# A change to a kernel

A Trainium2 kernel in raw Bass. Each change is traced through the code before it is run; then its result is given, and at the end why.

## The inputs

From the reference program:

~~~python
kernel_name = 'mk_gnn_preln_d4_gnn_r16_0a44e4'
~~~

The reference program's inputs, by name, type and shape:

~~~text
x: float32 [6250, 128]
src: int32 [200000]
dst: int32 [200000]
edge_type_8: int32 [200000]
edge_weight1: float32 [200000, 1]
L0_gnn_W: float32 [128, 256]
L0_gnn_b: float32 [128]
L1_gnn_W1: float32 [128, 128]
L1_gnn_b1: float32 [128]
L1_gnn_W2: float32 [128, 1]
L1_gnn_b2: float32 [1]
L1_gnn_W4: float32 [128, 128]
L1_gnn_b4: float32 [128]
L2_gnn_Wp: float32 [128, 128]
L2_gnn_bp: float32 [128]
L2_gnn_Wl: float32 [128, 128]
L2_gnn_bl: float32 [128]
L2_gnn_Wr: float32 [128, 128]
L3_gnn_weight: float32 [8, 128, 128]
L3_gnn_loop_weight: float32 [128, 128]
~~~

## The kernel

This version passes the check below. Parts that the changes do not touch are left out, as marked.

~~~python
import concourse.bass as bass
from concourse import mybir
from concourse.alu_op_type import AluOpType as ALU
from contextlib import ExitStack
import itertools
ACT = mybir.ActivationFunctionType
AXX = mybir.AxisListType.X
F32, I32, U32, BF16 = mybir.dt.float32, mybir.dt.int32, mybir.dt.uint32, mybir.dt.bfloat16
P = 128
TPG = 4
WIN = 64
CH = 4
NSLOT = 10
HP_SLOT = 7
HP_FIRST = 5
H3_SLOT = 5
NONE = 4
NONE_F = 3
PACK = 2
PACK_SHARE = 1168 / 1563
FIRST_SHARE = 1160 / 1563
LATE_TURN, LATE_ADD = 5, 3
BUNDLE = 128
PACKS3 = ((4, 36), (2, 76), (1, 148))
WIN3, SLOTS3, NQ3 = 2, 16, 3
HEAD_END, HEAD_WIN, HEAD_SPAN, HEAD_BATCH = 66, 16, 11, 4
SPAN = 108
MARGIN = 64
H3 = 3 * 128 + 4
MULTIPLY_STEP = 7
H_FIRST, H_VECTOR = 4, 4
KEYS3_TURNS = {3: "keys3_rows", 6: "keys3_spread", 9: "keys3_keys", 13: "keys3_total", 15: "keys3_outside"}
EARLY = 2
NQS = 3
NSR = 4
N_PREP = 17
WEIGHTS_ROUND, EDGES_ROUND = 4, 5
EPS_LN, EPS_NORM = 1e-5, 1e-12
class Sem:
    def __init__(self, handle):
        self.handle, self.value = handle, 0
    def up(self, by=1):
        self.value += by
        return self.value
def gnn_program(nc, ins, out):
    x_in = ins["x"]
    n_nodes, d = x_in.shape
# ... lines 48 to 50 left out
    nb = -(-n_nodes // P)
# ... lines 52 to 55 left out
    npt = int(PACK_SHARE * nt + 1e-6) // TPG * TPG
# ... lines 57 to 74 left out
    nt3 = PACKS3[-1][1]
# ... lines 76 to 117 left out
    with ExitStack() as ctx:
        def sb(name, shape, dt=F32):
            return ctx.enter_context(nc.sbuf_tensor(name, shape, dt))
        def sem(name):
            return Sem(ctx.enter_context(nc.semaphore(name)))
        def dram(name, shape, dt=F32):
            return nc.dram_tensor(name, shape, dt, kind="Internal").ap()
# ... lines 125 to 138 left out
        hp_words = TPG * (2 * P + 1)
        spare = sb("rows", [P, HP_FIRST * hp_words])
        assert NSLOT * TPG * P <= HP_FIRST * hp_words
        rows = spare[:, 0:NSLOT * TPG * P].rearrange("p (a b c) -> p a b c", b=TPG, c=P)
        h3_words = TPG * H3 // 2
# ... lines 144 to 177 left out
        pairs3 = third[:, at3 + nb * w3:at3 + (1 + NQ3) * nb * w3].rearrange("p (s k) -> p s k", s=NQ3)
        stage_rel = third[:, at3 + nb * w3:at3 + nb * w3 + 3 * n_rel * P].rearrange("p (s f) -> p s f", s=3)
        assert at3 + nb * w3 + 3 * n_rel * P <= nb * H3 // 2
        at3 += (1 + NQ3) * nb * w3
        srow3 = third[:, at3:at3 + NQ3 * P].rearrange("p (s r) -> p s r", s=NQ3)
        assert at3 + NQ3 * P <= nb * H3 // 2
        weights3 = acc[:, 1, :].rearrange("p (q c) -> p q c", c=SLOTS3 * n_rel)
        tmp_words = sb("tmp", [P, 4 * CH * P])
        tmp = tmp_words[:, :].rearrange("p (s b f) -> p s b f", s=4, f=P)
        srow = tmp_words[:, 0:NSR * P // 2].bitcast(BF16).rearrange("p (s r) -> p s r", r=P)
        src_row = tmp_words[:, NSR * P // 2:NSR * P // 2 + npt]
        n_key = (nb * wmax + 1) // 2 * 2
        iota_k = tmp_words[:, NSR * P // 2 + npt:NSR * P // 2 + npt + n_key // 2].bitcast(mybir.dt.int16)
        n_late = npt - npt0
        srow_late = tmp_words[:, 0:NSR * P // 2].bitcast(BF16).rearrange("p (s r) -> p s r", r=P)
        src_row_late = tmp_words[:, NSR * P // 2:NSR * P // 2 + n_late]
        at = NSR * P // 2 + n_late
        iota_late = tmp_words[:, at:at + n_key // 2].bitcast(mybir.dt.int16)
        pairs_late = tmp_words[:, at + n_key // 2:at + 3 * (n_key // 2)].bitcast(BF16).rearrange("p (s k) -> p s k", s=2)
        idx_late = tmp_words[:, at + n_key // 2:at + n_key // 2 + n_late].bitcast(U32)
        assert at + 3 * (n_key // 2) <= 4 * CH * P
        turned_words = sb("turned_words", [P, max(2 * CH * P + nt3, NQS * n_key // 2)])
        hT = turned_words[:, 0:2 * CH * P].rearrange("p (s e) -> p s e", s=2)
        hid = hT
        pairs = turned_words[:, 0:NQS * n_key // 2].bitcast(BF16).rearrange("p (s k) -> p s k", s=NQS)
        base_head = sb("base_head", [1, len(heads)], I32)
        sums_head = tmp_words[:, 0:2 * HEAD_BATCH * P].rearrange("p (s w) -> p s w", s=2)
        src_row3 = turned_words[:, 2 * CH * P:2 * CH * P + nt3]
        col_node3 = sb("col_node3", [SLOTS3, len(bundles3)])
        base3_int = sb("base3_int", [1, len(bundles3)], I32)
        n_inside3 = sb("n_inside3", [P, 1])
        outside3 = sb("outside3", [1, 1], I32)
        key = sb("key", [P, npt])
        key3 = key[:, 0:nth]
        rest0 = key[:, 0:2 * CH * P].rearrange("p (s b f) -> p s b f", s=2, f=P)
        wsum = sb("wsum", [BUNDLE, P + 2])
        gsum = sb("gsum", [P, P + 2])
        sum3 = wsum[:, 0:P]
        out3 = gsum[0:SLOTS3, 0:P]
        oneh = sb("oneh", [P, NONE_F, TPG, P])
        oneh_words = oneh[:, :, :, :].rearrange("p s t w -> p (s t w)")
        base_row = oneh_words[0:1, 0:ng]
        onehb = oneh_words[:, 0:NONE * TPG * P // 2].bitcast(BF16).rearrange("p (s t w) -> p s t w", s=NONE, w=P)
        onesb = sb("onesb", [P, P], BF16)
        zed = sb("zed", [P, 2, TPG])
        nmr = sb("nmr", [P, nb])
        gate = sb("gate", [P, 2, TPG])
        stats = sb("stats", [P, 2, CH, 6])
        mv = sb("mv", [P, nb, 2])
        std = sb("std", [P, nb])
        rstd = sb("rstd", [P, nb])
        indeg = sb("indeg", [P, nb])
        rdeg = sb("rdeg", [P, nb])
        sumw = sb("sumw", [P, nb])
        nrm = sb("nrm", [P, nb])
# ... lines 233 to 250 left out
        ps = [ctx.enter_context(nc.psum_tensor(f"ps{i}", [P, 512], F32)) for i in range(8)]
# ... lines 252 to 274 left out
        s_row = [sem(f"s_row{i}") for i in range(max(NSLOT, HP_SLOT))]
# ... lines 276 to 330 left out
        gen_sems = [{k: ctx.enter_context(nc.semaphore(f"g{layer}_{k}")) for k in
# ... lines 332 to 362 left out
        def bcast(v, m):
            return v[:, :].unsqueeze(1).to_broadcast([P, m, P])
        def rows_of(tab, c, m):
            return tab[c * P:(c + m) * P, :].rearrange("(b p) f -> p b f", p=P)
        plan = []
# ... lines 368 to 377 left out
        def take_bank():
            k = turn_at["first"] + turn_at["bank"] % turn_at["of"]
            while k in bank_held:
                assert len(bank_held) < 6
                turn_at["bank"] += 1
                k = turn_at["first"] + turn_at["bank"] % turn_at["of"]
            turn_at["bank"] += 1
            bank_held.add(k)
            return k, bank_free.get(k)
        def give_bank(k, sem, n):
            bank_held.remove(k)
            bank_free[k] = (sem, n)
        def node_up(count=1):
            return s_node.up(count)
        def x_up(c, count=1):
            x_now[c] = s_node.up(count)
            return x_now[c]
        def plan_turn(c, m, slot):
            tr, hT = s_tr.up(), s_hT.up()
            plan.append(("turn", dict(c=c, m=m, slot=slot, h=h_at[c], pst=pst_free.get(slot, 0), tr=tr,
                                      hT_free=hT_free.get(slot, 0), hT=hT)))
            pst_free[slot] = hT
            hT_at[c] = hT
            h_tr[c] = tr
        def plan_self_mm(layer, c, m, slot):
            k, free = take_bank()
            mm = s_mm.up()
            hT_free[slot] = mm
            plan.append(("self_mm", dict(layer=layer, c=c, m=m, slot=slot, hT=hT_at[c], bank=k, free=free, mm=mm)))
            return k, mm
# ... lines 408 to 423 left out
        def plan_split(layer, c, m, ready, slot=None):
# ... lines 425 to 440 left out
        def plan_splits(todo):
            parts = [plan_split(2, c, m, split_ready[c], k % 3) for k, (c, m) in enumerate(todo)]
            for k in range(len(parts) + 2):
                for j in (k, k - 1, k - 2):
                    if 0 <= j < len(parts):
                        next(parts[j])
                yield
# ... lines 448 to 450 left out
        def plan_affine(c, m):
            n_aff[c] = s_aff.up()
            plan.append(("ln_affine", dict(c=c, m=m, nmr=n_nmr[c], x=max(x_now[c], h_read.get(c, 0)), tr=h_tr[c],
                                           pack=h_pack["n"], store=list(h_kept))))
        def plan_stats(layer, i, c, m):
            plan.append(("ln_stats", dict(layer=layer, i=i, c=c, m=m, x=x_now.get(c, 0), stats=s_ln.up(), aggr=s_ln.up(),
                                          std=s_std.up())))
            std = s_std.value
            yield
            plan.append(("ln_scale", dict(c=c, m=m, std=std, recip=s_ln.up(), nmr=s_ln.up())))
            n_nmr[c] = s_ln.value
        def plan_pre(layer, i, c, m, early=False):
# ... lines 463 to 527 left out
        def plan_late_self(layer):
            for i, (c, m) in enumerate(chunks):
                slot = EARLY if layer == 1 else i % 2
                plan_turn(c, m, slot)
                yield
                k, mm = plan_self_mm(layer, c, m, slot)
                yield
                plan_self_add(layer, i, c, m, k, mm)
                yield
# ... lines 537 to 596 left out
        def plan_chunk(layer, i, c, m, added=0, gen=0, early=False):
            yield from plan_post(layer, i, c, m, added, gen)
            if layer < 3:
                yield from plan_pre(layer + 1, i, c, m, early)
        def rounds(chains):
            chains, running = list(chains), []
            while chains or running:
                if chains:
                    running.append(chains.pop(0))
                running = [r for r in running if next(r, "end") != "end"]
                yield
        def interleave(chains):
            for _ in rounds(chains):
                pass
        def plan_edges_in():
            plan.append(("edges_f32", dict(last=s_prep.up(4))))
            n_flt = s_prep.value
            yield
            for v in range(len(edge_maps)):
                for b0 in range(0, nr, CH):
                    k, free = take_bank()
                    turned_at, copied = s_prepT.up(), s_prep.up()
                    plan.append(("edges_turn", dict(v=v, b0=b0, m=min(CH, nr - b0), bank=k, free=free, flt=n_flt,
                                                    turned=turned_at, copied=copied)))
                    give_bank(k, s_prep, copied)
                    yield
# ... lines 623 to 654 left out
        slot_free = {slot: (s_park, s_park.value) for slot in range(H3_SLOT)}
        taken = set()
        n_scat_head = {}
        def plan_heads(rel):
            slot_free.clear()
            n_copy, n_put, tails = {}, {}, []
            plan.append(("heads_begin", dict(tabh=s_tabh.value, node=s_node.value)))
            def scatter(g, one, row):
                e = head_of[g]
                first, last = g == heads[e][0], g == heads[e][-1]
# ... lines 665 to 676 left out
            def finish(k):
                members = head_batches[k]
                n_rel_h[k] = s_hrel.up()
                bank = members[-1] % 3
                plan.append(("rels_h", dict(half=k % 2, n=len(members), bank=bank, copy=n_copy[members[-1]])))
                yield
                for j, e in enumerate(members):
                    plan.append(("add_h", dict(e=e, j=j, bank=bank, rel=n_rel_h[k], add=s_add.value)))
                    s_add.up()
                n_put[members[-1]] = s_add.value
            n_row, n_one = {}, {}
            for g in range(ng3, HEAD_END + 1):
                if g < HEAD_END:
                    n_row[g] = s_row[g % NSLOT].up(16 * tiles[g])
                    plan.append(("gather_h", dict(g=g, slot=g % NSLOT, free=slot_free.get(g % NSLOT))))
                    n_one[g] = s_one.up()
                    plan.append(("onehot_h", dict(g=g, scat=n_scat_head.get(g - NONE_F, 0))))
                next(rel, None)
                if g % 3:
                    next(rel, None)
                for tail in [t for t in tails]:
                    if next(tail, "end") == "end":
                        tails.remove(tail)
                if g > ng3:
                    scatter(g - 1, n_one[g - 1], n_row[g - 1])
            for tail in tails:
                for _ in tail:
# ... lines 704 to 706 left out
        def plan_edges(layer):
# ... lines 708 to 710 left out
                slot_free.clear()
            g0 = (npg0, 0, npg, HEAD_END)[layer]
            sums = 2 if layer < 2 else 1
            n_row, n_one, n_scat = {}, {}, {}
            if layer == 3:
                n_scat.update(n_scat_head)
                added_before = s_add.value
            n_bc, n_pw, n_oneT, n_expand, n_hid, n_z, n_gate = ({} for _ in range(7))
            def gather(g):
                if g in n_row:
                    return
                sl = g % slots
                n_row[g] = s_row[sl].up(16 * tiles[g])
                plan.append(("gather", dict(layer=layer, g=g, slot=sl, free=slot_free.get(sl))))
            def onehot(g):
                n_one[g] = s_one.up()
                plan.append(("onehot", dict(layer=layer, g=g, scat=n_scat.get(g - (NONE if layer in (0, 2) else NONE_F), 0),
                                            gate=n_gate.get(g, 0))))
            n_group, n_gturn, n_gadd = {}, {}, {}
            tails, far_tails = [], {}
            def scatter(g):
                v = g_bundle_of[g]
                n_scat[g] = s_scat.up()
                slot_free[g % slots] = (s_scat, n_scat[g])
                first, last = g == g_bundles[v][0], g == g_bundles[v][-1]
                banks = 3 if layer == 3 else 2
# ... lines 737 to 744 left out
            def finish_far(v, scat):
                st = dict(layer=layer, v=v, sums=sums, scat=scat, lo=s_glo.up(), free=n_gturn.get(v - 1, 0))
                if layer != 1:
                    st["mid"], st["hi"] = s_gev.up(), s_gev.up()
                plan.append(("far_out", st))
                n_gturn[v] = s_gturn.up()
                yield
                plan.append(("far_turn", st))
                yield
                plan.append(("far_add", dict(v=v, sums=sums, turn=n_gturn[v], add=s_add.value)))
                n_gadd[v] = s_add.up()
            def finish3(v, scat):
                yield
                plan.append(("far3_add", dict(v=v, scat=scat, add=s_add.value)))
                n_gadd[v] = s_add.up()
# ... lines 760 to 783 left out
            def plan_packs(t_lo, t_hi, nqs):
                n_cnt, n_pair, n_cev = {}, {}, {}
                lag, late = nqs - 1, layer == 1
                def compare(i):
                    n_pair[i] = s_pair.up()
                    plan.append(("pair", dict(i=i, w=width_of[i // PACK], count=n_cnt.get(i - nqs, 0), pair=n_pair[i], late=late)))
                def count(i):
                    k, start, stop = i // PACK, i % PACK == 0, i % PACK == PACK - 1
                    w, u = width_of[k], bundle_of[k]
# ... lines 793 to 832 left out
                def load(u):
                    plan.append(("load", dict(u=u, pack=n_pk.get(u - 2, 0), store=list(h_store))))
                    s_cld[u % 2].up(16)
# ... lines 836 to 903 left out
            def fetch_window(g):
                v = g_bundle_of[g]
                first = g == g_bundles[v][0]
                n_bc[g] = s_bc[g % 3].up(16)
                if first:
                    n_pw[v] = s_pw[v % 2].up(16)
                plan.append(("fetch_window", dict(g=g, v=v, first=first, oneT=n_oneT.get(g - 3, 0),
                                                  expand=n_expand.get(g_bundles[v - 2][-1], 0) if v > 1 else 0)))
            def onehot_t(g):
                n_oneT[g] = s_oneT.up()
                plan.append(("onehot_t", dict(g=g, bc=n_bc[g], expand=n_expand.get(g - 2, 0))))
            def expand(g):
                v = g_bundle_of[g]
                n_expand[g] = s_expand.up()
                plan.append(("expand", dict(g=g, v=v, oneT=n_oneT[g], pw=n_pw[v], hid=n_hid.get(g - 2, 0))))
            def hidden(g):
                n_hid[g] = s_hid.up()
                plan.append(("hidden", dict(g=g, slot=g % slots, expand=n_expand[g], row=n_row[g], diff=s_diff.up(),
                                            z=n_z.get(g - 2, 0))))
            def gates(g):
                n_z[g], n_gate[g] = s_z.up(), s_gate.up()
                plan.append(("gates", dict(g=g, hid=n_hid[g], z=n_z[g], gate=n_gate.get(g - 2, 0), one=n_one.get(g - 2, 0))))
# ... lines 926 to 1015 left out
        def plan_general(layer, sums, g0):
            plan.append(("general", dict(layer=layer, sums=sums, g0=g0, add=s_add.value, gen=s_gen.up(),
                                         tab=[s.value for s in s_tab])))
        for layer in range(4):
# ... lines 1020 to 1025 left out
                def relations():
                    for k in range(len(chains) + 1):
                        if k < len(chains):
                            next(chains[k])
                            yield k
                        if k:
                            for _ in chains[k - 1]:
                                yield k
                            yield k
                turn_at["first"], turn_at["of"] = 0, 3
                made = iter(chains)
                def some_h(count):
                    for chain in itertools.islice(made, count):
                        next(chain)
                def step_updates():
                    for chain in updates:
                        next(chain, None)
# ... lines 1043 to 1066 left out
        def outside_flag(eng, layer):
            flag = outside3 if layer == 3 else outside
            return eng.value_load(flag[0:1, 0:1], min_val=0, max_val=n_edges + (npt + nth) * P)
        def general_vector(e, layer, sums, lo, hi, in_packs):
            q = gen_sems[layer]
            idx = tables[layer][1]
            with e.Fori(lo, hi) as g:
# ... lines 1074 to 1090 left out
                if layer in (0, 2):
                    e.wait_ge(q["row"], (g + 1) * (16 * TPG))
                    e.tensor_tensor(out=gen_rows[layer], in0=gen_to[layer][:, :, P:2 * P], in1=gen_to[layer][:, :, 2 * P:3 * P],
                                    op=ALU.add)
# ... lines 1095 to 1097 left out
                if layer == 1:
                    e.wait_ge(q["row"], (g + 1) * (16 * TPG))
                    e.wait_ge(q["prow"], (g + 1) * (16 * TPG))
                    e.tensor_tensor(out=gen_pd, in0=gen_pd, in1=gen_rows[1][:, :, 0:P], op=ALU.subtract)
# ... lines 1102 to 1123 left out
        def general_gpsimd(e, layer):
            q = gen_sems[layer]
            table = tables[layer][0]
            with e.Fori(0, ng) as g:
                e.wait_ge(q["idx"], g + 1)
                e.sem_inc(q["seen"])
                for t in range(TPG):
                    e.indirect_dma_start(out=gen_to[layer][:, t, 0:table.shape[1]], out_offset=None, in_=table[:, :],
                                         in_offset=bass.IndirectOffsetOnAxis(ap=gen_idx[:, t:t + 1], axis=0)
                                         ).then_inc(q["row"], 16)
                for t in range(TPG if layer == 1 else 0):
                    e.indirect_dma_start(out=gen_pd[:, t, :], out_offset=None, in_=tab_pb[:, :],
                                         in_offset=bass.IndirectOffsetOnAxis(ap=gen_tgt[:, t:t + 1], axis=0)
                                         ).then_inc(q["prow"], 16)
        def general_scalar(e, layer):
            q = gen_sems[layer]
            with e.Fori(0, ng) as g:
                e.wait_ge(q["z"], g + 1)
                e.activation(gate[:, 0, :], zed[:, 0, :], ACT.Sigmoid, bias=b2[:, 0:1]).then_inc(q["gate"], 1)
        def general_tensor(e, layer, sums):
            q = gen_sems[layer]
            at = P if layer == 1 else 0
            with e.Fori(0, ng) as g:
                e.wait_ge(q["row"], (g + 1) * (16 * TPG))
                e.sem_inc(q["seen"])
                with e.Fori(0, nb) as b:
# ... lines 1150 to 1155 left out
        def sync_program(sp):
# ... lines 1157 to 1176 left out
            for kind, st in plan:
# ... lines 1178 to 1201 left out
                elif kind == "keys3":
                    sp.wait_ge(s_park.handle, s_park.value)
                    sp.wait_ge(s_count.handle, s_count.value)
                    sp.dma_start(tmp_words[:, 0:nt3].bitcast(U32), parked[0][:, 0:nt3]).then_inc(s_idx3.handle, 16)
                    sp.dma_start(idx_head, parked[0][:, nt3:nth]).then_inc(s_idxh.handle, 16)
                elif kind == "late":
# ... lines 1208 to 1272 left out
        def gpsimd_program(pool):
            pool.memset(ident[:, :], 0.0).then_inc(s_const.handle, 1)
            pool.memset(ones[:, :], 1.0).then_inc(s_const.handle, 1)
            pool.memset(onesb[:, :], 1.0).then_inc(s_const.handle, 1)
            pool.memset(eps_ln[:, :], EPS_LN).then_inc(s_const.handle, 1)
            pool.iota(iota_b[:, :], [[1, P]], base=0, channel_multiplier=0,
                      allow_small_or_imprecise_dtypes=True).then_inc(s_const.handle, 1)
            pool.iota(iota_p[:, :], [[1, 1]], base=0, channel_multiplier=1,
                      allow_small_or_imprecise_dtypes=True).then_inc(s_const.handle, 1)
            pool.iota(iota_k[:, :], [[1, n_key]], base=0, channel_multiplier=0).then_inc(s_const.handle, 1)
            pool.wait_ge(s_const.handle, n_const - 1)
            pool.affine_select(out=ident[:, :], in_=ident[:, :], compare_op=ALU.not_equal, fill=1.0,
                               base=0, pattern=[[-1, P]], channel_multiplier=1).then_inc(s_const.handle, 1)
            for kind, st in plan:
                if kind == "add_bias0":
                    c, m = st["c"], st["m"]
                    pool.wait_ge(s_h.handle, st["h"])
                    if c == 0:
                        pool.wait_ge(s_wgt.handle, n_wgt)
                    pool.tensor_tensor(out=x[:, c:c + m, :], in0=x[:, c:c + m, :], in1=bcast(bias0, m), op=ALU.add
                                       ).then_inc(s_bias0.handle, 1)
                elif kind == "rows":
                    gpsimd_rows(pool, st)
                elif kind == "windows":
                    pool.wait_ge(s_prep.handle, st["start"])
                elif kind == "edges_begin":
# ... lines 1299 to 1304 left out
                    elif st["layer"] == 3:
                        pool.wait_ge(s_late.handle, s_late.value)
                elif kind == "gather":
                    g = st["g"]
                    table, idx = tables[st["layer"]]
                    sl = st["slot"]
                    to = (rows_h3, rows_hp, rows_h3, rows_at)[st["layer"]][sl]
                    n = table.shape[1]
                    if st["free"]:
                        pool.wait_ge(st["free"][0].handle, st["free"][1])
                    for t in range(tiles[g]):
                        col = g * TPG + t
                        pool.indirect_dma_start(out=to[:, t, 0:n], out_offset=None, in_=table[:, :],
                                                in_offset=bass.IndirectOffsetOnAxis(ap=idx[:, col:col + 1], axis=0)
                                                ).then_inc(s_row[sl].handle, 16)
                elif kind == "heads_begin":
                    pool.wait_ge(s_tabh.handle, st["tabh"])
                elif kind == "gather_h":
                    g, sl = st["g"], st["slot"]
                    if st["free"]:
                        pool.wait_ge(st["free"][0].handle, st["free"][1])
                    for t in range(tiles[g]):
                        col = g * TPG + t
                        pool.indirect_dma_start(out=rows_at[sl][:, t, :], out_offset=None, in_=tab_pb[:, :],
                                                in_offset=bass.IndirectOffsetOnAxis(ap=idx_src[:, col:col + 1], axis=0)
                                                ).then_inc(s_row[sl].handle, 16)
                elif kind == "iota_late":
                    pool.wait_ge(s_node.handle, st["node"])
                    pool.iota(iota_late, [[1, n_key]], base=0, channel_multiplier=0).then_inc(s_iota_late.handle, 1)
                elif kind == "late":
                    pool.wait_ge(s_pack.handle, st["pack"])
                    pool.iota(iota3, [[1, nb * w3]], base=0, channel_multiplier=0,
                              allow_small_or_imprecise_dtypes=True).then_inc(s_iota3.handle, 1)
                elif kind == "post_mm" and st["layer"] == 0:
                    c, m = st["c"], st["m"]
                    pool.wait_ge(s_mm.handle, st["mm"])
# ... lines 1341 to 1349 left out
        def scalar_program(act):
# ... lines 1351 to 1355 left out
            for kind, st in plan:
# ... lines 1357 to 1383 left out
                elif kind == "ln_h":
# ... lines 1385 to 1388 left out
                    if st["x"]:
                        act.wait_ge(s_node.handle, max(st["x"], st["read"]))
                        act.wait_ge(s_tr.handle, st["tr"])
                        act.wait_ge(s_pack.handle, st["pack"])
# ... lines 1393 to 1465 left out
                elif kind == "evict":
# ... lines 1467 to 1472 left out
                    for bank, q0, q1, _, _, done in st["parts"]:
                        act.wait_ge(s_count.handle, done)
                        act.copy(to[:, q0:q1, place:place + w],
                                 ps[2 + bank][:, 0:(q1 - q0) * w].rearrange("p (q w) -> p q w", w=w)).then_inc(s_cev.handle, 1)
                elif kind == "pack_out":
                    width = st["width"]
# ... lines 1479 to 1500 left out
                elif kind == "far_out":
# ... lines 1502 to 1505 left out
                    at = 0 if st["layer"] == 1 else 2 * P
                    act.copy(gsum[:, 0:n_part], far_banks[st["v"] % 2][:, at:at + n_part]).then_inc(s_glo.handle, 1)
                elif kind == "heads_begin":
                    act.wait_ge(s_node.handle, st["node"])
                elif kind == "sum_h":
                    at = st["at"] * P
                    act.wait_ge(s_scat.handle, st["scat"])
                    if st["rel"]:
                        act.wait_ge(s_hrel.handle, st["rel"])
                    act.copy(sums_head[:, st["half"], at:at + P], far3_banks[st["bank"]][:, 0:P]).then_inc(s_hsum.handle, 1)
                elif kind == "gates":
                    g = st["g"]
# ... lines 1518 to 1534 left out
        def vector_program(dve):
# ... lines 1536 to 1540 left out
            for kind, st in plan:
# ... lines 1542 to 1627 left out
                    dve.tensor_copy(stage_rel[:, sl, half:2 * half], node_banks[st["bank"][1]][:, 0:half]
                                    ).then_inc(s_node.handle, 1)
                elif kind == "sums_out":
# ... lines 1631 to 1633 left out
                    dve.tensor_copy(to[:, c:c + m], node_banks[st["bank"]][:, 0:m]).then_inc(s_node.handle, 1)
                    if st["layer"] == 0:
                        dve.wait_ge(s_node.handle, st["node"])
                        dve.tensor_scalar(rdeg[:, c:c + m], indeg[:, c:c + m], 1.0, None, ALU.max).then_inc(s_node.handle, 1)
                        dve.wait_ge(s_node.handle, st["node"] + 1)
                        dve.reciprocal(rdeg[:, c:c + m], rdeg[:, c:c + m]).then_inc(s_node.handle, 1)
# ... lines 1640 to 1648 left out
                elif kind == "norm":
                    v = nrm[:, st["c"]:st["c"] + st["m"]]
                    dve.wait_ge(s_relu.handle, st["root"])
                    dve.tensor_scalar(v, v, EPS_NORM, None, ALU.max).then_inc(s_node.handle, 1)
                    dve.wait_ge(s_node.handle, st["low"])
                    dve.reciprocal(v, v).then_inc(s_node.handle, 1)
                elif kind == "add_normed":
                    c, m = st["c"], st["m"]
                    dve.wait_ge(s_node.handle, max(st["x"], st["scale"]))
                    for j in range(m):
                        last = dve.scalar_tensor_tensor(
# ... lines 1660 to 1730 left out
                    dve.tensor_tensor(out=a, in0=a, in1=far3_banks[st["bank"]][:, at:at + HEAD_WIN], op=ALU.add
                                      ).then_inc(s_add.handle, 1)
# ... lines 1733 to 1741 left out
                elif kind == "pair3":
                    i, slot = st["i"], st["i"] % NQ3
                    if st["count"]:
                        dve.wait_ge(s_count3.handle, st["count"])
                    if i == 0:
                        dve.wait_ge(s_iota3.handle, 1)
# ... lines 1748 to 1752 left out
                elif kind == "put3":
# ... lines 1754 to 1756 left out
                    dve.tensor_scalar(place[0:n, st["u"] % 2, 0:WIN], iota_b[0:n, 0:WIN], col_node3[0:n, st["u"]:st["u"] + 1], None,
                                      ALU.is_equal).then_inc(s_place3.handle, 1)
                elif kind == "add3":
                    u = st["u"]
# ... lines 1761 to 1784 left out
                    dve.wait_ge(s_scat.handle, st["scat"])
                    if st["add"]:
                        dve.wait_ge(s_add.handle, st["add"])
                    start = dve.value_load(base_bint[0:1, u:u + 1], min_val=0, max_val=npad - P)
                    a = acc[:, 0, bass.ds(start, P)]
                    dve.tensor_tensor(out=a, in0=a, in1=far3_banks[st["v"] % 3][:, 0:P], op=ALU.add).then_inc(s_add.handle, 1)
                elif kind == "pair":
                    i, w = st["i"], st["w"]
                    if st["count"]:
                        dve.wait_ge(s_count.handle, st["count"])
                    if not st["late"]:
                        dve.tensor_scalar(srow[:, i % NSR, :], iota_k[:, 0:P], src_row[:, i:i + 1], None, ALU.is_equal)
                        dve.tensor_scalar(pairs[:, i % NQS, 0:nb * w], iota_k[:, 0:nb * w], key[:, i:i + 1], None, ALU.is_equal
                                          ).then_inc(s_pair.handle, 1)
                    else:
                        dve.wait_ge(s_iota_late.handle, 1)
                        j = i - npt0
                        dve.tensor_scalar(srow_late[:, i % NSR, :], iota_late[:, 0:P], src_row_late[:, j:j + 1], None, ALU.is_equal)
                        dve.tensor_scalar(pairs_late[:, i % 2, 0:nb * w], iota_late[:, 0:nb * w], key[:, i:i + 1], None, ALU.is_equal
                                          ).then_inc(s_pair.handle, 1)
                elif kind == "pack_out":
                    u, width = st["u"], st["width"]
                    if st["turn2"]:
                        dve.wait_ge(s_turn.handle, st["turn2"])
                    dve.tensor_scalar(place[0:width, u % 2, :], iota_b[0:width, :], col_node[0:width, u:u + 1], None,
                                      ALU.is_equal).then_inc(s_place.handle, 1)
                    dve.wait_ge(s_wlo.handle, st["wlo"])
                    dve.tensor_tensor(out=wsum[0:width, 0:P], in0=ps[st["bank"]][0:width, P:2 * P], in1=wsum[0:width, 0:P], op=ALU.add
                                      ).then_inc(s_wev.handle, 1)
                    dve.wait_ge(s_wev.handle, st["wmid"])
                    dve.tensor_tensor(out=wsum[0:width, 0:P], in0=ps[st["bank"]][0:width, 0:P], in1=wsum[0:width, 0:P], op=ALU.add
                                      ).then_inc(s_wev.handle, 1)
# ... lines 1817 to 1825 left out
                elif kind == "onehot_t":
# ... lines 1827 to 1831 left out
                    dve.tensor_scalar(onehT[:, g % 2, 0:m * P], dst_bc[:, g % 3, 0:m * P], win_node[:, g:g + 1], None,
                                      ALU.is_equal).then_inc(s_oneT.handle, 1)
                elif kind == "hidden":
                    g = st["g"]
                    m, sl = tiles[g], g % 2
                    v = ps_t[sl][:, 0:m * P].rearrange("p (t f) -> p t f", f=P)
                    dve.wait_ge(s_expand.handle, st["expand"])
                    dve.wait_ge(s_row[st["slot"]].handle, st["row"])
                    dve.tensor_tensor(out=v, in0=v, in1=rows_hp[st["slot"]][:, 0:m, 0:P], op=ALU.subtract
                                      ).then_inc(s_diff.handle, 1)
# ... lines 1842 to 1844 left out
                    dve.scalar_tensor_tensor(out=hid[:, sl, 0:m * P].rearrange("p (t f) -> p t f", f=P), in0=v, scalar=0.0,
                                             in1=bcast(w2, m), op0=ALU.max, op1=ALU.mult).then_inc(s_hid.handle, 1)
                elif kind == "general":
                    layer, sums, g0 = st["layer"], st["sums"], st["g0"]
# ... lines 1849 to 1867 left out
        def window_rows():
            return scratch[0:1, row_at[3]:row_at[4]], scratch[0:1, row_at[4]:row_at[5]].bitcast(BF16)
        def vector_rows(dve, st):
# ... lines 1871 to 1874 left out
            for u0, u1, n_p, w, floor in sections:
                a, b = bundles[u0][0], bundles[u0][0] + (u1 - u0) * n_p
                dve.tensor_scalar(bundle_row[:, u0:u1], first[:, a:b].rearrange("p (u n) -> p u n", n=n_p)[:, :, 0],
                                  float(ceiling - P), float(floor), ALU.min, ALU.max).then_inc(s_prep.handle, 1)
            for v0, v1, n_g, floor in g_sections:
                a, b = g_bundles[v0][0], g_bundles[v0][0] + (v1 - v0) * n_g
                dve.tensor_scalar(bundle_row[:, len(bundles) + v0:len(bundles) + v1],
                                  gd[0:1, a:b, 0].rearrange("p (v n) -> p v n", n=n_g)[:, :, 0], float(npad - P), float(floor),
                                  ALU.min, ALU.max).then_inc(s_prep.handle, 1)
        def gpsimd_rows(pool, st):
            gd = dst_rel[:, 0:ng * TPG].rearrange("p (g t) -> p g t", t=TPG)
# ... lines 1886 to 1918 left out
        def vector_sources(dve, st):
# ... lines 1920 to 1923 left out
            n = st["base"]
            dve.tensor_scalar(u_blk, idx_src[:, 0:npt], 7, None, ALU.logical_shift_right).then_inc(s_prep.handle, 1)
            dve.tensor_scalar(u_row, idx_src[:, 0:npt], P - 1, None, ALU.bitwise_and).then_inc(s_prep.handle, 1)
            for u0, u1, n_p, w, floor in sections:
                a, b = bundles[u0][0], bundles[u0][0] + (u1 - u0) * n_p
# ... lines 1929 to 1933 left out
        def vector_windows(dve, st):
# ... lines 1935 to 1954 left out
            dve.tensor_scalar(win_node[:, :], group_bank[:, 0:ng], iota_p[:, 0:1], None, ALU.add).then_inc(s_prep.handle, 1)
            dve.tensor_scalar(f_in, key[:, :], 0.0, None, ALU.is_ge).then_inc(s_prep.handle, 1)
            dve.tensor_tensor(out=u_blk.bitcast(F32), in0=key[:, :], in1=wvec, op=ALU.is_lt).then_inc(s_prep.handle, 1)
            dve.tensor_tensor(out=f_blk, in0=f_blk, in1=wvec, op=ALU.mult).then_inc(s_prep.handle, 1)
            dve.wait_ge(s_prepT.handle, st["cols"])
# ... lines 1960 to 1965 left out
            dve.wait_ge(s_prep.handle, n + 2)
            dve.tensor_tensor(out=key[:, :], in0=key[:, :], in1=f_in, op=ALU.mult).then_inc(s_prep.handle, 1)
            dve.tensor_scalar(gi, gd, 0.0, None, ALU.is_ge).then_inc(s_prep.handle, 1)
            dve.wait_ge(s_prep.handle, n + 4)
            dve.tensor_scalar(key[:, :], key[:, :], 1.0, None, ALU.subtract).then_inc(s_prep.handle, 1)
            n += 5
            assert n == st["prep"]
# ... lines 1973 to 1986 left out
        def rows3():
            at = 9 * nt3
            return tmp_words[0:1, at:at + nt3], tmp_words[0:1, at + nt3:at + nt3 + len(bundles3) * SLOTS3]
        def heads_row():
            at = 10 * nt3 + len(bundles3) * SLOTS3 + nth - nt3
            return tmp_words[0:1, at:at + HEAD_END - ng3], tmp_words[0:1, at + HEAD_END - ng3:at + HEAD_END - ng3 + nth - nt3]
# ... lines 1993 to 2125 left out
        def vector_post(dve, st):
# ... lines 2127 to 2146 left out
            elif layer == 2:
# ... lines 2148 to 2156 left out
                dve.tensor_scalar(ex, o, 0.0, None, ALU.min).then_inc(s_node.handle, 1)
                dve.tensor_scalar(o, o, 0.0, None, ALU.max).then_inc(s_node.handle, 1)
                dve.memset(acc[:, 0, c * P:(c + m) * P], 0.0).then_inc(s_zero.handle, 1)
            else:
                dve.tensor_tensor(out=xc, in0=v, in1=xc, op=ALU.add).then_inc(s_node.handle, 1)
        def tensor_program(pe):
            pe.wait_ge(s_const.handle, n_const)
            for kind, st in plan:
# ... lines 2165 to 2273 left out
                elif kind == "count3":
                    slot = st["i"] % NQ3
                    pe.wait_ge(s_pair3.handle, st["pair"])
                    if st["free"]:
                        pe.wait_ge(s_cev3.handle, st["free"])
# ... lines 2279 to 2311 left out
                elif kind == "scatter_h":
                    g, m, slot = st["g"], tiles[st["g"]], st["slot"]
                    pe.wait_ge(s_one.handle, st["one"])
                    pe.wait_ge(s_row[slot].handle, st["row"])
                    if st["first"]:
                        if st["copy"]:
# ... lines 2318 to 2331 left out
                elif kind == "scatter":
                    g, v, m, slot = st["g"], st["v"], tiles[st["g"]], st["slot"]
                    pe.wait_ge(s_one.handle, st["one"])
                    pe.wait_ge(s_row[slot].handle, st["row"])
                    if st["first"] and st["add"]:
                        pe.wait_ge(s_add.handle, st["add"])
# ... lines 2338 to 2355 left out
                        pe.wait_ge(s_gev.handle, st["hi"])
                    last = pe.matmul(bank[:, 0:P], gsum[:, 0:P], ident[:, :], start=True, stop=True)
                    if st["sums"] == 2:
                        last = pe.matmul(bank[:, P:2 * P], gsum[:, P:P + 1].to_broadcast([P, P]), ident[:, :],
                                         start=True, stop=True)
                    last.then_inc(s_gturn.handle, 1)
                elif kind == "count":
                    i, w, start, stop = st["i"], st["w"], st["start"], st["stop"]
                    pe.wait_ge(s_pair.handle, st["pair"])
                    for bank, q0, q1, evicted, signals, _ in st["parts"]:
                        if evicted:
                            pe.wait_ge(s_cev.handle, evicted)
                        rows_of_source = srow_late if st["late"] else srow
                        pair = pairs_late[:, i % 2, :] if st["late"] else pairs[:, i % NQS, :]
                        last = pe.matmul(ps[2 + bank][:, 0:(q1 - q0) * w], rows_of_source[:, i % NSR, :], pair[:, q0 * w:q1 * w],
                                         start=start, stop=stop)
                        if signals:
                            last.then_inc(s_count.handle, 1)
                elif kind == "pack_mm":
                    u, width, q0, q1 = st["u"], st["width"], st["q0"], st["q1"]
                    n_part = 3 * P + 1 if st["sums"] == 2 else 3 * P
                    if q0 == 0:
                        if st["layer"] == 0:
                            pe.wait_ge(s_cev.handle, st["cev"])
                        else:
                            pe.wait_ge(s_cld[u % 2].handle, st["cld"])
                        if st["wev"]:
# ... lines 2383 to 2413 left out
                        general_tensor(pe, st["layer"], st["sums"])
# ... lines 2415 to 2422 left out
_INS = ["x", "src", "dst", "edge_type_8", "edge_weight1", "L0_gnn_W", "L0_gnn_b", "L1_gnn_W1", "L1_gnn_b1",
        "L1_gnn_W2", "L1_gnn_b2", "L1_gnn_W4", "L1_gnn_b4", "L2_gnn_Wp", "L2_gnn_bp", "L2_gnn_Wl", "L2_gnn_bl",
        "L2_gnn_Wr", "L3_gnn_weight", "L3_gnn_loop_weight"]
def kernel(**inputs):
# ... lines 2427 to 2431 left out
    for name in _INS:
        a = np.ascontiguousarray(inputs[name])
        arrays["in_" + name] = a
        args[name] = nc.dram_tensor("in_" + name, a.shape, mybir.dt.from_np(a.dtype), kind="ExternalInput").ap()
    out = nc.dram_tensor("out_x", args["x"].shape, F32, kind="ExternalOutput").ap()
# ... lines 2437 to 2440 left out
~~~

## The check

Each version is built for the chip and then run in the instruction-level simulator with its race detector on. The run must end, and the outputs must be finite and agree with the reference within bounds. A version can fail by a data race, a semaphore race, a deadlock, NaN or inf, wrong values, a read of memory that it has not written, or a refusal by the build. The simulator fills memory that was never written with NaN and refuses most reads of bytes that still belong to an earlier tile. The race detector takes semaphore waits and drains, with what follows from them, as order. Queue order serves between TensorE's matmuls and transposes, except in the row-tile case below; on another engine it does not order a compute instruction's write after an earlier compute instruction's read, whatever the distance. It also counts as data races, when nothing orders them, two engines on one PSUM bank and 32-partition quadrant, reads included; two matmuls from different row tiles of one tiling mode into one bank and quadrant; and two Pool instructions in which different Q7 cores both read or both write the same 16 partitions, the cores being counted from each operand's start partition. A wait on an engine's compute instruction covers its earlier compute instructions. Most reads of SBUF or PSUM bytes last written under another tensor's name are refused, padding included.

## Change 1, to the kernel above

~~~diff
--- before.py
+++ after.py
@@ -11,6 +11,7 @@
 WIN = 64
 CH = 4
 NSLOT = 10
+IN_FLIGHT = 2
 HP_SLOT = 7
 HP_FIRST = 5
 H3_SLOT = 5
@@ -687,8 +688,9 @@
             n_row, n_one = {}, {}
             for g in range(ng3, HEAD_END + 1):
                 if g < HEAD_END:
+                    row = s_row[g % NSLOT].value
                     n_row[g] = s_row[g % NSLOT].up(16 * tiles[g])
-                    plan.append(("gather_h", dict(g=g, slot=g % NSLOT, free=slot_free.get(g % NSLOT))))
+                    plan.append(("gather_h", dict(g=g, slot=g % NSLOT, free=slot_free.get(g % NSLOT), row=row)))
                     n_one[g] = s_one.up()
                     plan.append(("onehot_h", dict(g=g, scat=n_scat_head.get(g - NONE_F, 0))))
                 next(rel, None)
@@ -720,8 +722,9 @@
                 if g in n_row:
                     return
                 sl = g % slots
+                row = s_row[sl].value
                 n_row[g] = s_row[sl].up(16 * tiles[g])
-                plan.append(("gather", dict(layer=layer, g=g, slot=sl, free=slot_free.get(sl))))
+                plan.append(("gather", dict(layer=layer, g=g, slot=sl, free=slot_free.get(sl), row=row)))
             def onehot(g):
                 n_one[g] = s_one.up()
                 plan.append(("onehot", dict(layer=layer, g=g, scat=n_scat.get(g - (NONE if layer in (0, 2) else NONE_F), 0),
@@ -1283,6 +1286,11 @@
             pool.wait_ge(s_const.handle, n_const - 1)
             pool.affine_select(out=ident[:, :], in_=ident[:, :], compare_op=ALU.not_equal, fill=1.0,
                                base=0, pattern=[[-1, P]], channel_multiplier=1).then_inc(s_const.handle, 1)
+            landed = []
+            def wait_landed():
+                if len(landed) >= IN_FLIGHT:
+                    slot, count = landed[-IN_FLIGHT]
+                    pool.wait_ge(s_row[slot].handle, count)
             for kind, st in plan:
                 if kind == "add_bias0":
                     c, m = st["c"], st["m"]
@@ -1314,6 +1322,8 @@
                         pool.wait_ge(st["free"][0].handle, st["free"][1])
                     for t in range(tiles[g]):
                         col = g * TPG + t
+                        wait_landed()
+                        landed.append((sl, st["row"] + 16 * (t + 1)))
                         pool.indirect_dma_start(out=to[:, t, 0:n], out_offset=None, in_=table[:, :],
                                                 in_offset=bass.IndirectOffsetOnAxis(ap=idx[:, col:col + 1], axis=0)
                                                 ).then_inc(s_row[sl].handle, 16)
@@ -1325,6 +1335,8 @@
                         pool.wait_ge(st["free"][0].handle, st["free"][1])
                     for t in range(tiles[g]):
                         col = g * TPG + t
+                        wait_landed()
+                        landed.append((sl, st["row"] + 16 * (t + 1)))
                         pool.indirect_dma_start(out=rows_at[sl][:, t, :], out_offset=None, in_=tab_pb[:, :],
                                                 in_offset=bass.IndirectOffsetOnAxis(ap=idx_src[:, col:col + 1], axis=0)
                                                 ).then_inc(s_row[sl].handle, 16)
~~~

### Trace

1. Hunks, in order.
- `IN_FLIGHT = 2`: a new constant, no buffer.
- `plan_heads`: `row = s_row[g % NSLOT].value` is taken before `.up(16 * tiles[g])` and goes into the "gather_h" step.
- `plan_edges.gather`: the same with `sl = g % slots`, into the "gather" step.
- `gpsimd_program`: a list `landed` and `wait_landed()`, which waits on `s_row[slot]` for `landed[-2]`.
- "gather" branch: before each `indirect_dma_start`, a call of `wait_landed()` and an append of `(sl, st["row"] + 16 * (t + 1))`.
- "gather_h" branch: the same, with `rows_at[sl]` as destination.
No buffer, PSUM bank, shape or access pattern is altered. The only semaphores touched are the `s_row` ones, and only by additional waits on the Pool queue.

2. Plan side: is `row` the right base? `Sem.up` adds and returns the new value, so `row` is the count before the group and `n_row[g]` is `row + 16 * tiles[g]`. For a full group with `TPG = 4` in a fresh slot, `row` = 0, `n_row` = 64, and the appended targets are 16, 32, 48, 64. The next group in that slot has `row` = 64 and targets 80, 96, 112, 128. The last target equals `n_row[g]`. In `gather` the early return `if g in n_row: return` stands before the new line, so no group is counted twice. The arithmetic agrees with the increments.

3. Order of emission: could a target belong to a DMA not yet issued? `landed` grows as Pool walks `plan`, and the entry is appended immediately before its own DMA is emitted. `wait_landed()` runs before the append, so `landed[-2]` names the DMA two places earlier, already issued on this same queue. With 0 or 1 entries there is no wait. Hence no wait depends on a later Pool instruction.

4. Deadlock: does an earlier DMA need anything from after the wait? Each DMA's slot wait (`pool.wait_ge(st["free"][0].handle, st["free"][1])`) precedes its issue, and an issued DMA needs no other instruction. It completes by itself, so the value asked for is reached. Pool stalls longer, yet the consumers' counts do not change. Nothing in the printed lines clears `s_row`, so the values only rise. This suspicion closes on the issue order in step 3.

5. By-hand trips of the "gather" branch, first group of four tiles in slot 0, with `row` = 0.
- t=0: `landed` is empty, no wait; entry (0, 16); DMA A issued, +16 on `s_row[0]`.
- t=1: one entry, no wait; entry (0, 32); DMA B issued, +16 on `s_row[0]`.
- t=2: two entries; `landed[-2]` is (0, 16); Pool waits `s_row[0] >= 16`.
At that wait, A and B are both in flight and both increment `s_row[0]`. The value 16 is meant to be A's.

6. Can B supply it? Both are Pool DMAs with `.then_inc(s_row[sl].handle, 16)` on one handle, and between their issues there is no wait on A. The Trainium skill's DMA page says DMAs through the same engine are not ordered as to writes, that nothing orders DMAs across the 16 engines, and that the semaphore counts engine completions of +1 each. It warns of exactly this arithmetic: with two DMAs in flight on one semaphore, a wait for the first one's count can pass before the first has fully landed, because the second's early completions fill the count; it asks for one semaphore per in-flight slot. So 16 may come from A, from B, or from a mixture. The increments that satisfy the wait are not determined.

7. Middle trip, t=3 of that group: `landed[-2]` is (0, 32), Pool waits `s_row[0] >= 32`. By count alone A, B and C are issued, and any two of the three can give 32, since the wait in step 5 did not prove A done. The same ambiguity repeats.

8. Group boundary, next group g+1 in slot 1: at its t=0, `landed[-2]` is (0, 48), with A to D (total 64) issued on `s_row[0]`; D may fill for C. At its t=1, `landed[-2]` is (0, 64): the full count of that slot, which no subset can reach, so this one wait is clean. At its t=2, the target is (1, 16) with two DMAs outstanding on `s_row[1]`, ambiguous again. For a four-tile group, three of the four targets are partial sums with a later DMA of the same semaphore in flight.

9. Could the earlier code have had the same form, and thus show that it is accepted? The printed consumers wait only for whole groups: `pe.wait_ge(s_row[slot].handle, st["row"])` in "scatter" and "scatter_h", where `st["row"]` there is built from `n_row`, and `dve.wait_ge(s_row[st["slot"]].handle, st["row"])` in "hidden". A whole-group count needs every DMA issued on that slot so far; the slot's next group is issued only after `slot_free`, a `s_scat` count from after the consumer. The general path waits `(g + 1) * (16 * TPG)`, again whole. The change therefore introduces partial-count waits that the printed code did not use.

10. Key collision: the "gather" step dictionary has a new key `row`, and "scatter" uses its own dictionary, so the consumer's `st["row"]` is not replaced. The new names `landed` and `IN_FLIGHT` are defined before use; in the closure `landed` is only read and appended, so no unbound local arises.

11. Does the ambiguity depend on the size of groups? `tiles` is defined in lines left out. With one tile per group there would be no ambiguity, but `TPG = 4` and the loops `for t in range(tiles[g])`, with `rows_at[sl][:, t, :]` laid out for `TPG` tiles, make multi-tile groups the normal case. Even a two-tile group fails: the next group's t=0 waits for the partial 16 with both DMAs outstanding.

12. "gather_h": the same calls, slot `g % NSLOT`, so the same partial waits at its t=2 and t=3. `wait_ge` on Pool is a sequencer operation with no operand to refuse. The unchanged data consumers still wait for whole counts, so values, NaN and unwritten reads give no separate fault.

13. Weighing. Data stays ordered by the whole-group waits, and there is no deadlock, since each new wait concerns DMAs already issued. The fault is the wait itself: `s_row[0] >= 16` with A and B both outstanding on that semaphore can be met by different increments. It is present from the first multi-tile gather, on the first trip with t=2. The residual doubt is whether the detector credits DMAs of one Pool queue with an order of completion; the Trainium skill gives none. The forecast is a semaphore race.

Verdict before the run: it fails with a semaphore race (chance of passing: 20 in 100).

### Result

The version failed with a semaphore race.

~~~text
SemaphoreRace: Pool (I-2657) waits for semaphore $135 s_row2 >= 16, which can be met by Pool (I-2651) (incremented it to 16) and also by Pool (I-2654) (incremented it to 32): on hardware the wait may pass after either.
~~~

## Trying a fix

Step 6 found it: Pool's I-2657 waits for `s_row2` >= 16 while I-2651 (to 16) and I-2654 (to 32) are both outstanding. A repair must wait only for totals of everything issued on a semaphore; mending `wait_landed()` covers both gather branches and needs no new semaphore.

~~~diff
--- before.py
+++ after.py
@@ -1289,7 +1289,7 @@
             landed = []
             def wait_landed():
-                if len(landed) >= IN_FLIGHT:
-                    slot, count = landed[-IN_FLIGHT]
-                    pool.wait_ge(s_row[slot].handle, count)
+                if len(landed) % IN_FLIGHT == 0:
+                    for slot, count in dict(landed[-IN_FLIGHT:]).items():
+                        pool.wait_ge(s_row[slot].handle, count)
             for kind, st in plan:
                 if kind == "add_bias0":
~~~

Pool now waits after each pair for the last count of every slot in it: 32, then 64 in a fresh four-tile group, or one full total per slot across a boundary. No subset can reach these, and later increments on the slot are issued after the wait. At most two gathers stay in flight. Each wait concerns issued DMAs, so no deadlock is expected. The risk is an increment of `s_row` in left-out lines. Chance of passing: 92 in 100.

The patched version passed the check.

The run confirms, in the simulator and not on a chip, that waiting for full totals cures the fault. The third gather now needs both earlier ones landed, so the rolling overlap is lost. "32, then 64" holds only when a group starts a pair; otherwise the waits begin at 16 with one gather issued. "At most two gathers stay in flight" fails in `general_gpsimd`, whose gathers bypass `wait_landed()` and could be limited too. "A repair must wait only for totals" is stricter than the rule: a smaller count is also safe where the increments that it leaves out are ordered after those that it counts.

## Why change 1 failed

A semaphore wait must not be satisfiable by different increments; the rule is the checker's, and the Trainium skill's DMA page gives the reason, engines that finish independently. Before the change, the printed waits on `s_row` asked for a group's whole count, which no subset reaches.

On a chip the wait could also pass early, but only the pacing would suffer: the consumers still wait for whole groups, and the passing kernel has no `IN_FLIGHT` limit.

The trace in hindsight. The forecast was right, and steps 5 and 6 decided it; slot 0 in step 5 was only a worked example.

Step 9 is false in "the slot's next group is issued only after `slot_free`, a `s_scat` count": `slot_free.clear()` leaves the first group in a slot after it with no `slot_free` wait, and one printed table holds `(s_park, s_park.value)`. Step 9's claim that `row` in "scatter" comes from `n_row` rests on left-out lines for `plan_edges`.

Steps 7, 8 and 11 recount correctly, and the patched version uses the kind of wait that step 8 calls clean, the full count issued so far on a slot. Step 13's doubt is settled: being issued on one Pool queue does not order the increments of two DMAs when the detector judges a wait on the semaphore that they share.

To carry over. When a change adds a wait on a DMA semaphore, list every DMA that may be outstanding on that semaphore at that point: a target below the total they can bring the count to is ambiguous, even when all were issued from one queue, unless the DMAs that it leaves out were issued only after a wait had covered those that it counts.
